# A change to a kernel

A Trainium2 kernel in raw Bass for eight cores. Each change is traced through the code before it is run; then its result is given, and at the end why.

## The inputs

From the reference program:

~~~python
kernel_name = 'mk_prb_d1_jaxref_2048_062567'
def setup_inputs(seed: int = 0):
    np.random.seed(seed)
    _w = jnp.asarray
    def _L0_attn_setup():
        import jax, jax.numpy as jnp
        import numpy as np
        N_HEAD = 16
        RMS_EPS = 1.1920929e-07
        def _rotate_half(u):
            u1 = u[..., ::2]
            u2 = u[..., 1::2]
            return jnp.stack((-u2, u1), axis=-1).reshape(u.shape)
        def _rope_sin_cos(T, D):
            inv_freq = 1.0 / 10000.0 ** (jnp.arange(0, D, 2, dtype=jnp.float32) / D)
            t = jnp.arange(T, dtype=jnp.float32)
            freqs = t[:, None] * inv_freq[None, :]
            sin = jnp.repeat(jnp.sin(freqs), 2, axis=-1)
            cos = jnp.repeat(jnp.cos(freqs), 2, axis=-1)
            return (sin[None, None], cos[None, None])
        def _rms_norm(u):
            return u * jax.lax.rsqrt(jnp.mean(u * u, axis=-1, keepdims=True) + RMS_EPS)
        key = jax.random.key(seed)
        k1, k2, k3 = jax.random.split(key, 3)
        B, T, C = (2, 2048, 2048)
        x = jax.random.normal(k1, (B, T, C), dtype=jnp.float32)
        W_qkv = jax.random.normal(k2, (3 * C, C), dtype=jnp.float32) * 0.02
        W_o = jax.random.normal(k3, (C, C), dtype=jnp.float32) * 0.02
        return {'x': x, 'W_qkv': W_qkv, 'W_o': W_o}
    _L0_attn_in = _L0_attn_setup()
    def _L0_ffn_setup():
        import jax, jax.numpy as jnp
        import numpy as np
        NUM_EXPERTS = 32
        TOP_K = 4
        HIDDEN = 2048
        INTER = 768
        key = jax.random.key(seed)
        k1, k2, k3, k4 = jax.random.split(key, 4)
        hidden_states = jax.random.normal(k1, (4, 512, HIDDEN), dtype=jnp.float32)
        gate = jax.random.normal(k2, (HIDDEN, NUM_EXPERTS), dtype=jnp.float32) * 0.02
        gate_up_proj = jax.random.normal(k3, (NUM_EXPERTS, HIDDEN, 2 * INTER), dtype=jnp.float32) * 0.02
        down_proj = jax.random.normal(k4, (NUM_EXPERTS, INTER, HIDDEN), dtype=jnp.float32) * 0.02
        return {'hidden_states': hidden_states, 'gate': gate, 'gate_up_proj': gate_up_proj, 'down_proj': down_proj}
    _L0_ffn_in = _L0_ffn_setup()
    _d = {
        "L0_attn_x": _L0_attn_in["x"],
        "L0_attn_W_qkv": _L0_attn_in["W_qkv"],
        "L0_attn_W_o": _L0_attn_in["W_o"],
        "L0_ffn_gate": _L0_ffn_in["gate"],
        "L0_ffn_gate_up_proj": _L0_ffn_in["gate_up_proj"],
        "L0_ffn_down_proj": _L0_ffn_in["down_proj"],
    }
    _x0 = _d["L0_attn_x"]
    _d["L0_attn_x"] = jax.random.normal(jax.random.fold_in(jax.random.key(seed), 1), (4, 2048, 2048), dtype=_x0.dtype)
    del _x0
    return _d
~~~

## The kernel

This version passes the check below. Parts that the changes do not touch are left out, as marked.

~~~python
import numpy as np
import ml_dtypes
import concourse.bass as bass
import concourse.mybir as mybir
from concourse.bass_utils import run_bass_kernel_spmd
F32 = mybir.dt.float32
BF16 = mybir.dt.bfloat16
U32 = mybir.dt.uint32
I32 = mybir.dt.int32
AF = mybir.ActivationFunctionType
ALU = mybir.AluOpType
AX = mybir.AxisListType
P = 128
D = 2048
H = 16
HD = 128
TOWN = 1024
TSEQ = 2048
NE = 32
FI = 768
KD = D // P
KF = FI // P
NT = TOWN // P
NTS = TSEQ // P
NB = 2 * NE
NPC = 6
PW = 6144
# ... lines 28 to 34 stand in the diff
SB_TOP = 229344
def attention_steps():
# ... lines 37 to 47 left out
def expert_steps():
    out = [("TX", 0, 0)]
    for e in range(NE):
# ... lines 51 to 58 left out
                ("HT", m, 0), piece_step(m, 4), piece_step(x, 2)]
        if e + 1 < NE:
# ... lines 61 to 67 stand in the diff
    every = [i for i, st in enumerate(exp) if st[0] != "TX"]
    slots, ends = every[:-SPARE], every[-NT:]
    out, pos = list(att[:LEAD]), LEAD
# ... lines 71 to 81 left out
SCHED = schedule()
ENTS = [(g, half * NT + i, max(0, (i - 4 * g) * P), i >= 4 * g)
        for g in range(2) for i in range(4 * g + 4) for half in range(2)]
ENTS = [en for g in range(2) for en in ENTS if en[0] == g]
# ... lines 86 to 93 left out
        for half in range(2):
            m["LN", i, half] = (nm % 4, nm // 4)
            nm += 1
    for kind, u, v in SCHED:
# ... lines 98 to 120 left out
MU, AU, AF_COUNT = bank_uses()
GU_ORDER = [(u, v) for kind, u, v in SCHED if kind == "GU"]
def build_nc():
    nc = bass.Bass("TRN2", target_bir_lowering=False)
    x_d = nc.dram_tensor("x_tiles", [NTS, P, D], F32, kind="ExternalInput")
    watt_d = nc.dram_tensor("watt", [64, P, 2048], F32, kind="ExternalInput")
# ... lines 127 to 141 stand in the diff
        esz = {BF16: 2, F32: 4, U32: 4, I32: 4}[dtype]
        nbytes = int(np.prod(shape[1:])) * esz
        assert SB_BASE + off + nbytes <= SB_TOP, (name, off, nbytes)
        return nc.alloc_sbuf_tensor_at(name, shape, dtype, offset=SB_BASE + off)
    xnT = at("xnT", [P, KD * TSEQ], BF16, 0)
    resid = at("resid", [P, NT * D], F32, 0)
    RING = 65536
    ring = [at(f"ring{i}", [P, PW], BF16, RING + i * 12288) for i in range(NR)]
    WR = RING + NR * 12288
    wring = [at(f"wring{i}", [P, 2048], BF16, WR + i * 4096) for i in range(NW)]
    AT = WR + NW * 4096
    vbuf = at("vbuf", [P, NTS * 256], BF16, AT)
# ... lines 154 to 161 left out
    rope = at("rope_sb", [P, 2 * TSEQ], BF16, AT + 25600)
# ... lines 163 to 165 left out
    M0 = C0 + 2048
    xT = [at(f"xT{i}", [P, D], BF16, M0 + i * 4096) for i in range(2)]
    yb = [at(f"yb{i}", [P, D // 2], F32, M0 + 8192 + i * 4096) for i in range(2)]
    xg = at("xg", [P, D], BF16, M0 + 16384)
    hb = [at(f"hb{i}", [P, FI], BF16, M0 + 20480 + i * 1536) for i in range(2)]
    hT = at("hT", [P, FI], BF16, M0 + 23552)
    gs = [at(f"gs{i}", [P, 192], F32, M0 + 25088 + i * 768) for i in range(2)]
    sl = [at(f"sl{i}", [P, 192], F32, M0 + 26624 + i * 768) for i in range(2)]
# ... lines 174 to 182 stand in the diff
    identb = at("identb", [P, P], BF16, C1)
    permb = at("permb", [P, P], BF16, C1 + 256)
# ... lines 185 to 196 stand in the diff
    r_eq = at("r_eq", [P, 256], F32, RT + 1024)
    r_c = at("r_c", [P, 256], F32, RT + 2048)
    r_oh = [at(f"r_oh{j}", [P, 256], F32, RT + 3072 + 1024 * j) for j in range(4)]
# ... lines 200 to 211 left out
    r_xe = at("r_xe", [P, 32], F32, RT + 9856)
    r_v = at("r_v", [P, 256], F32, RT + 9984)
    r_v4 = at("r_v4", [P, 32], F32, RT + 11008)
# ... lines 215 to 220 stand in the diff
    PA = [ES.enter_context(nc.psum_tensor(f"PA{i}", [P, 512], F32)) for i in range(4)]
    PMb = [t[:].bitcast(BF16) for t in PM]
    sem = lambda n: ES.enter_context(nc.semaphore(n))
    m_full = [sem(f"m_full{i}") for i in range(4)]
    m_free = [sem(f"m_free{i}") for i in range(4)]
    a_full = [sem(f"a_full{i}") for i in range(4)]
    a_free = [sem(f"a_free{i}") for i in range(4)]
    c_const = sem("c_const")
    c_rope = sem("c_rope")
    c_id = sem("c_id")
    c_fc = sem("c_fc")
# ... lines 232 to 238 stand in the diff
    rt_ex = sem("rt_ex")
    rt_m = sem("rt_m")
# ... lines 241 to 249 stand in the diff
    sum_dve = sem("sum_dve")
    sq_act = sem("sq_act")
# ... lines 252 to 269 left out
    def xcols(k, c0, n):
        return xnT[:, k * TSEQ + c0: k * TSEQ + c0 + n]
    def x_half(half, i):
        return xnT[:].rearrange("p (k t) -> p k t", t=TSEQ)[:, 8 * half:8 * half + 8, i * P:(i + 1) * P]
# ... lines 274 to 280 stand in the diff
        if kind == "W":
            return 48 + 4 * u + v
# ... lines 283 to 291 left out
    def m_read(engine, *key):
        bank, n = MU[key]
        engine.wait_ge(m_free[bank], n + 1)
    def a_filled(engine, *key):
        engine.wait_ge(a_full[AU[key][0]], AF_COUNT[key])
    def a_read(engine, *key):
        bank, n = AU[key]
        engine.wait_ge(a_free[bank], n + 1)
    def pe_ln(tensor, i):
        tensor.wait_ge(ln_out, i + 1)
        for half in range(2):
            bank, n = MU["LN", i, half]
            if n:
# ... lines 305 to 330 stand in the diff
        if tt == 0:
            for w in (w0, w0 + 1):
                tensor.wait_ge(w_in[w % NW], w_count(w))
        if n:
            tensor.wait_ge(a_free[bank], n)
        for s in range(2):
            for k in range(KD):
                mm = tensor.matmul(out=PA[bank][:, s * 256:(s + 1) * 256],
                                   lhsT=xcols(k, (2 * tt + s) * P, P),
                                   rhs=wring[(w0 + k // 8) % NW][:, (k % 8) * 256:(k % 8 + 1) * 256],
                                   start=(k == 0), stop=(k == KD - 1))
        mm.then_inc(a_full[bank], 1)
# ... lines 343 to 346 left out
    def pe_ssq(tensor, h, t):
        bank, n = AU["SS", h, t]
        if n:
            tensor.wait_ge(a_free[bank], n)
# ... lines 351 to 361 left out
        bank, n = AU["Q", h, t]
# ... lines 363 to 370 left out
        g, kt, c0, masked = ENTS[t]
# ... lines 372 to 403 left out
        bank, n = AU["W", og, tb]
# ... lines 405 to 415 left out
        for half in range(2):
# ... lines 417 to 430 left out
    def pe_gu(tensor, b, i):
# ... lines 432 to 435 left out
        bank, n = MU["GU", b, i]
        tensor.wait_ge(m_free[bank], n)
        for k in range(KD):
            mm = tensor.matmul(out=PM[bank][:, 0:384], lhsT=xT[b % 2][:, k * P:(k + 1) * P],
                               rhs=buf[:, k * 384:(k + 1) * 384], start=(k == 0), stop=(k == KD - 1))
        mm.then_inc(m_full[bank], 1)
    def pe_ht(tensor, b):
        for i in range(4):
            m_read(tensor, "GU", b, i)
        bank, n = MU["HT", b, 0]
        tensor.wait_ge(m_free[bank], n)
# ... lines 447 to 449 left out
        tr.then_inc(m_full[bank], 1)
    def pe_dn(tensor, b, i):
# ... lines 452 to 454 left out
        for c in range(2):
            bank, n = MU["DN", b, 2 * i + c]
            tensor.wait_ge(m_free[bank], n)
            for j in range(KF):
                mm = tensor.matmul(out=PM[bank][:], lhsT=hT[:, j * P:(j + 1) * P],
                                   rhs=buf[:, j * 1024 + c * 512: j * 1024 + (c + 1) * 512],
                                   start=(j == 0), stop=(j == KF - 1))
# ... lines 462 to 479 stand in the diff
                pe_q(tensor, u, v)
            elif kind == "QP":
# ... lines 482 to 503 left out
    def act_rstd(scalar, h, t):
        bank, n = AU["SS", h, t]
        a_filled(scalar, "SS", h, t)
        scalar.activation(out=rbln[:], in_=PA[bank][:], func=AF.Ln,
                          bias=fconst[:, 1:2], scale=1.0 / HD).then_inc(a_free[bank], 1)
# ... lines 509 to 520 left out
        bank, n = AU["Q", h, t]
        a_filled(scalar, "Q", h, t)
        scalar.copy(out=q_sb[t % 2][:], in_=PA[bank][:]).then_inc(qk_ev, 1)
    def act_s(scalar, h, c):
        if 2 * c == GEND[0] + 1:
            act_sf(scalar, h, 0)
        for t in (2 * c, 2 * c + 1):
            g, kt, c0, masked = ENTS[t]
# ... lines 529 to 532 left out
            scalar.activation(out=attnT[t % 4][:, c0:512], in_=PA[bank][:, c0:512],
                              func=AF.Exp).then_inc(a_free[bank], 1)
    def act_sf(scalar, h, g):
        bank, n = AU["DE", h, g]
        scalar.wait_ge(av_pe, NEN * h + GEND[g] + 1)
        scalar.drain()
        scalar.activation(out=rbln[:], in_=PA[bank][:], func=AF.Ln).then_inc(a_free[bank], 1)
# ... lines 540 to 542 left out
        scalar.activation(out=rstd[:], in_=rbln[:], func=AF.Exp, scale=-1.0).then_inc(den_rb, 1)
    def act_gu(scalar, b, i, q):
# ... lines 545 to 552 left out
        scalar.activation(out=s[:], in_=s[:], func=AF.Exp, scale=-1.0).then_inc(silu_act, 1)
    def act_dn(scalar, b, i):
        bank, n = MU["DN", b, 2 * i]
# ... lines 556 to 563 stand in the diff
        scalar.dma_start(out=permb[:], in_=constb_d[1]).then_inc(c_const, 16)
# ... lines 565 to 610 stand in the diff
                act_q(scalar, u, v)
# ... lines 612 to 620 left out
            elif kind == "TX":
                bank, n = MU["TX", u, 1]
                scalar.wait_ge(m_full[bank], n + 1)
                scalar.copy(out=xT[u % 2][:, 8 * P:16 * P], in_=PMb[bank]).then_inc(m_free[bank], 1)
# ... lines 625 to 629 left out
        for s in range(2 * NT):
            half, tb = s // NT, s % NT
# ... lines 632 to 637 left out
    def v3(t, n=32):
        return t[:].rearrange("p (a b) -> p a b", b=n)
    def inner(ap, shape):
        return ap.unsqueeze(2).to_broadcast(shape)
    def outer(ap, shape):
        return ap.unsqueeze(1).to_broadcast(shape)
    def route_top4(vector):
        s832 = [P, 8, 32]
        iota = rtc[:, 0:32]
# ... lines 647 to 675 left out
        for tb in range(NT):
            vector.drain()
            add = vector.tensor_tensor(out=r_mc[:, (tb + 1) * 32:(tb + 2) * 32], in0=r_mc[:, tb * 32:(tb + 1) * 32],
                                       in1=r_m[:, tb * 32:(tb + 1) * 32], op=ALU.add)
        add.then_inc(rt_m, 1)
        vector.tensor_reduce(out=r_s[:], in_=m4, axis=AX.X, op=ALU.add)
# ... lines 682 to 688 stand in the diff
        s832 = [P, 8, 32]
# ... lines 690 to 770 left out
        vector.tensor_scalar(out=r_i[3][:], in0=r_i[1][:], scalar1=127, scalar2=None, op0=ALU.bitwise_and)
        vector.drain()
# ... lines 773 to 799 stand in the diff
        vector.drain()
        vector.tensor_tensor(out=qa[t % 2][:], in0=q_sb[t % 2][:], in1=rope[:, tg * 512:(tg + 1) * 512],
                             op=ALU.mult)
    def dve_rot(vector, h, t):
        tg = t if t < 2 else t - 2
        bank, n = AU["Q", h, t]
        vector.wait_ge(perm_pe, 6 * h + t + 1)
        vector.tensor_tensor(out=qb[:], in0=PA[bank][:], in1=rope[:, TSEQ + tg * 512:TSEQ + (tg + 1) * 512],
                             op=ALU.mult).then_inc(a_free[bank], 1)
        vector.drain()
        vector.tensor_add(out=qa[t % 2][:], in0=qa[t % 2][:], in1=qb[:]).then_inc(sum_dve, 1)
    def dve_norm(vector, h, t):
        dst, c0 = (qf, t * 512) if t < 2 else (kf, (t - 2) * 512)
        vector.wait_ge(ss_rstd, 6 * h + t + 1)
        vector.drain()
        vector.tensor_tensor(out=dst[:, c0:c0 + 512], in0=qa[t % 2][:], in1=rstd[:],
                             op=ALU.mult).then_inc(qk_out, 1)
# ... lines 817 to 822 left out
    def dve_s(vector, h, c):
        for t in (2 * c, 2 * c + 1):
            g, kt, c0, masked = ENTS[t]
            if masked:
                half = kt // NT
                bank, n = AU["SC", h, t]
                vector.wait_ge(a_free[bank], n + 1)
                vector.tensor_mul(out=attnT[t % 4][:, c0:c0 + P], in0=attnT[t % 4][:, c0:c0 + P],
                                  in1=maskm[:, half * P:(half + 1) * P]).then_inc(mk_dve, 1)
    def dve_sf(vector, h, g):
        bank, n = AU["AV", h, g]
# ... lines 834 to 836 left out
        vector.tensor_tensor(out=atst[g][:], in0=PA[bank][:], in1=rstd[:],
                             op=ALU.mult).then_inc(a_free[bank], 1)
    def dve_gate(vector, b, i, q):
        bank, n = MU["GU", b, i]
        vector.wait_ge(m_full[bank], n + 1)
        vector.tensor_scalar(out=gs[q % 2][:], in0=PM[bank][:, 0:192], scalar1=-80.0, scalar2=None,
                             op0=ALU.max).then_inc(gs_dve, 1)
    def dve_hidden(vector, b, i, q):
        bank, n = MU["GU", b, i]
# ... lines 846 to 849 left out
        vector.tensor_tensor(out=hb[b % 2][:, i * 192:(i + 1) * 192], in0=gs[q % 2][:],
                             in1=PM[bank][:, 192:384], op=ALU.mult).then_inc(m_free[bank], 1)
    def dve_dn(vector, b, i):
        bank, n = MU["DN", b, 2 * i + 1]
# ... lines 854 to 862 stand in the diff
        vector.drain()
        cols = slice(tb * D + og * 512, tb * D + og * 512 + 512)
        vector.tensor_tensor(out=resid[:, cols], in0=resid[:, cols], in1=PA[bank][:],
                             op=ALU.add).then_inc(a_free[bank], 1)
    def dve_sum(vector, s):
        half, tb = s // NT, s % NT
        vector.wait_ge(y4_in[s % 3], 16 * (s // 3 + 1))
# ... lines 870 to 888 stand in the diff
                elif late[0] == "QS":
                    dve_norm(vector, late[1], 5)
                else:
# ... lines 892 to 897 stand in the diff
                dve_norm(vector, u, 4)
# ... lines 899 to 915 left out
            elif kind == "TX":
                bank, n = MU["TX", u, 0]
                vector.wait_ge(m_full[bank], n + 1)
                vector.tensor_copy(out=xT[u % 2][:, 0:8 * P], in_=PMb[bank]).then_inc(m_free[bank], 1)
# ... lines 920 to 923 left out
            elif kind == "HT":
                bank, n = MU["HT", u, 0]
                vector.wait_ge(m_full[bank], n + 1)
                vector.tensor_copy(out=hT[:], in_=PMb[bank][:, 0:FI]).then_inc(m_free[bank], 1)
            elif kind == "DN":
                dve_dn(vector, u, v)
    bound = {}
    def load_piece(gpsimd, n):
        e, i = n // NPC, n % NPC
        if e == NE - 1 and i >= 4:
            gpsimd.indirect_dma_start(
                out=ring[n % NR][:], out_offset=None, in_=wall_d[:],
                in_offset=bass.IndirectOffsetOnAxis(ap=widx[:, i * 33 + NE:i * 33 + NE + 1], axis=0),
                bounds_check=bound[NE * NPC * P], oob_is_err=False).then_inc(r_in[n % NR], 16)
        else:
            gpsimd.dma_start(out=ring[n % NR][:],
                             in_=wall_d[n * P:(n + 1) * P, :]).then_inc(r_in[n % NR], 16)
    def load_other(gpsimd, n):
        e, i = n // NPC, n % NPC
        gpsimd.indirect_dma_start(
            out=ring[n % NR][:], out_offset=None, in_=wall_d[:],
            in_offset=bass.IndirectOffsetOnAxis(ap=widx[:, i * 33 + e:i * 33 + e + 1], axis=0),
            bounds_check=bound[NE * NPC * P], oob_is_err=False).then_inc(rx_in[n % NR], 16)
    def load_w(gpsimd, w):
        gpsimd.dma_start(out=wring[w % NW][:], in_=watt_d[w]).then_inc(w_in[w % NW], 16)
# ... lines 949 to 961 stand in the diff
        buf, landed, count = wo_buffer(j)
        gpsimd.dma_start(out=buf[:], in_=watt_d[48 + j]).then_inc(landed, 16)
    def w_ended(kind, u, v):
        if kind == "V" and v == NTS // 2 - 1:
            return [w_piece("V", u, 0), w_piece("V", u, 1)]
        if kind == "Q" and v in (1, 5):
# ... lines 968 to 1004 stand in the diff
            if kind in ("V", "Q", "W"):
# ... lines 1006 to 1014 left out
            elif kind == "TX":
                bank, n = MU["TX", u, 1]
                if u + 1 < NB:
                    gpsimd.wait_ge(m_full[bank], n + 1)
                    gather_x(gpsimd, u + 1)
            elif kind in ("GU", "DN"):
                piece = NPC * (u // 2) + (v if kind == "GU" else 4 + v)
                bank, n = MU[("GU", u, v) if kind == "GU" else ("DN", u, 2 * v + 1)]
                gpsimd.wait_ge(m_full[bank], n + 1)
# ... lines 1024 to 1033 left out
            scatter_y(gpsimd, late[0], late[1])
    def run_sync(sync):
# ... lines 1036 to 1046 stand in the diff
                sync.dma_start(out=ao_d[h][:, g * 512:(g + 1) * 512], in_=atst[g][:]).then_inc(at_st[g], 16)
        sync.dma_start(out=resid[:].rearrange("p (tb d) -> p tb d", d=D),
                       in_=x_d[:].rearrange("tb p d -> p tb d")[:, 0:NT, :]).then_inc(res_in, 16)
# ... lines 1050 to 1053 left out
        bank, n = MU["DN", NB - 1, 3]
        sync.wait_ge(m_full[bank], n + 1)
        sync.wait_ge(y_sc[0], 16 * NB)
        for s in range(2 * NT):
            half, tb = s // NT, s % NT
            if s == 2:
                sync.wait_ge(y_sc[1], 16 * NB)
# ... lines 1061 to 1075 left out
def _host_tables():
# ... lines 1077 to 1079 left out
    rope, masks = {}, {}
    for par in (0, 1):
        blocks = [2 * b + par for b in range(NT)] + [2 * b + 1 - par for b in range(NT)]
        pos = np.concatenate([np.arange(B * P, (B + 1) * P) for B in blocks]).astype(np.float64)
        fr = invr[:, None] * pos[None, :]
        rope[par] = np.stack([np.cos(fr), np.sin(fr)]).astype(ml_dtypes.bfloat16)
        masks[par] = np.stack([tri, np.full((P, P), float(par), dtype=np.float32)]).astype(ml_dtypes.bfloat16)
# ... lines 1087 to 1090 left out
    constb = np.stack([np.eye(P, dtype=np.float32), perm, np.ones((P, P), dtype=np.float32),
                       (np.arange(P)[:, None] < np.arange(P)[None, :]).astype(np.float32)]).astype(ml_dtypes.bfloat16)
    fconst = np.tile(np.array([[LN_EPS, RMS_EPS, -0.5 * np.log(HD), 0.0, 1.0, 0.0, 0.0, 0.0]],
                              dtype=np.float32), (P, 1))
# ... lines 1095 to 1098 left out
    return np.ascontiguousarray(np.concatenate([w, d], axis=1)).reshape(NE * NPC * P, PW)
# ... lines 1100 to 1112 left out
def _route_tables():
    rtc = np.zeros((P, 64), dtype=np.float32)
# ... lines 1115 to 1127 stand in the diff
    watt = _attention_pieces(np.asarray(L0_attn_W_qkv, dtype=np.float32), np.asarray(L0_attn_W_o, dtype=np.float32))
# ... lines 1129 to 1135 stand in the diff
        s, par = c // 2, c % 2
# ... lines 1137 to 1144 stand in the diff
    in_maps = make_in_maps(L0_attn_x, L0_attn_W_qkv, L0_attn_W_o, L0_ffn_gate,
                           L0_ffn_gate_up_proj, L0_ffn_down_proj)
# ... lines 1147 to 1149 left out
    for c in range(8):
        s, par = c // 2, c % 2
# ... lines 1152 to 1155 left out
~~~

## The check

Each version is built for the chip and then run in the instruction-level simulator with its race detector on. The run must end, and the outputs must be finite and agree with the reference within bounds. A version can fail by a data race, a semaphore race, a deadlock, NaN or inf, wrong values, a read of memory that it has not written, or a refusal by the build. The simulator fills memory that was never written with NaN and refuses most reads of bytes that still belong to an earlier tile. The race detector takes semaphore waits and drains, with what follows from them, as order. Queue order serves between TensorE's matmuls and transposes, except in the row-tile case below; on another engine it does not order a compute instruction's write after an earlier compute instruction's read, whatever the distance. It also counts as data races, when nothing orders them, two engines on one PSUM bank and 32-partition quadrant, reads included; two matmuls from different row tiles of one tiling mode into one bank and quadrant; and two Pool instructions in which different Q7 cores both read or both write the same 16 partitions, the cores being counted from each operand's start partition. A wait on an engine's compute instruction covers its earlier compute instructions. Most reads of SBUF or PSUM bytes last written under another tensor's name are refused, padding included.

## Change 1, to the kernel above

~~~diff
--- before.py
+++ after.py
@@ -28,7 +28,10 @@
 NR = 5
 NW = 4
 NX = 7
+XBUF = [0, 1, 2, 3, 4, 5, 6, 0, 1, 2, 4, 5, 6, 0, 1, 2]
+NTMP = 7
 FAR = 1 << 20
+FAR_TOK = 1 << 18
 LN_EPS = 1e-5
 RMS_EPS = 1.1920929e-07
 SB_BASE = 16512
@@ -61,7 +64,7 @@
             out.append(("TX", m + 2, 0))
         out += [piece_step(m, 5), piece_step(x, 3)]
     return out + [("HT", NB - 1, 0), piece_step(NB - 1, 4), piece_step(NB - 1, 5)]
-LEAD = 16
+LEAD = 4
 SPARE = 22
 def schedule():
     att, exp, wo = attention_steps(), expert_steps(), output_steps()
@@ -127,15 +130,13 @@
     gate_d = nc.dram_tensor("gate", [D, 32], F32, kind="ExternalInput")
     wall_d = nc.dram_tensor("wall", [NE * NPC * P, PW], F32, kind="ExternalInput")
     rtc_d = nc.dram_tensor("rtc", [P, 64], F32, kind="ExternalInput")
-    tokc_d = nc.dram_tensor("tokc", [P, 128], U32, kind="ExternalInput")
-    tab0_d = nc.dram_tensor("tab0", [P * NB, 4], U32, kind="ExternalInput")
+    routec_d = nc.dram_tensor("routec", [P, 192], BF16, kind="ExternalInput")
     rope_d = nc.dram_tensor("rope", [2, P, TSEQ], BF16, kind="ExternalInput")
     mask_d = nc.dram_tensor("maskm", [2, P, P], BF16, kind="ExternalInput")
     constb_d = nc.dram_tensor("constb", [4, P, P], BF16, kind="ExternalInput")
     fconst_d = nc.dram_tensor("fconst", [P, 8], F32, kind="ExternalInput")
     ao_d = nc.dram_tensor("ao_scr", [H, P, TOWN], BF16)
     xn_d = nc.dram_tensor("xn_scr", [TOWN, D], BF16)
-    tab_d = nc.dram_tensor("tab_scr", [P * NB, 4], U32)
     y4_d = [nc.dram_tensor(f"y4_scr{i}", [4 * TOWN, D // 2], F32) for i in range(2)]
     out_d = nc.dram_tensor("out", [NT, P, D], F32, kind="ExternalOutput")
     def at(name, shape, dtype, off):
@@ -174,9 +175,9 @@
     y4b = [at(f"y4b{i}", [P, 2 * D], F32, off) for i, off in enumerate((RING, RING + 16384, M0))]
     wend = [at(f"wend{i}", [P, 2048], BF16, RING + 32768 + i * 4096) for i in range(7)]
     xstage = [at(f"xstage{i}", [P, D], F32, off) for i, off in enumerate(
-        (M0, M0 + 8192, AT, AT + 25600, RING + 36864, RING + 45056, RING + 53248))]
+        (M0 + 8192, M0, AT + 25600, AT, RING + 36864, RING + 45056, RING + 53248))]
     xn_tmp = [at(f"xn_tmp{i}", [P, D], BF16, off) for i, off in enumerate(
-        (M0 + 16384, M0 + 20480, WR + 8192, WR + 12288))]
+        (M0 + 16384, M0 + 20480, WR + 8192, WR + 12288, RING + 24576, RING + 28672, RING + 32768))]
     lnst = [at(f"lnst{i}", [P, 24], F32, C0 + i * 96) for i in range(2)]
     lnrow = [at(f"lnrow{i}", [P, 8], F32, C0 + 256 + i * 32) for i in range(4)]
     C1 = M0 + 28160
@@ -185,12 +186,12 @@
     onesb2d = at("onesb2d", [P, P], BF16, C1 + 512)
     trib = at("trib", [P, P], BF16, C1 + 768)
     maskm = at("maskm_sb", [P, 2 * P], BF16, C1 + 1024)
-    tabS = at("tabS", [P, 4 * NB], U32, C1 + 1536)
+    tabS = at("tabS", [P, 2 * NB], U32, C1 + 1536)
     widx = at("widx", [P, 6 * 33], U32, C1 + 2560)
     rtc = at("rtc_sb", [P, 64], F32, C1 + 3360)
     fconst = at("fconst_sb", [P, 8], F32, C1 + 3680)
-    pay = at("pay", [P, 128], U32, C1 + 3712)
-    rowi = at("rowi", [P, 32], U32, C1 + 4224)
+    routec = at("routec_sb", [P, 192], BF16, C1 + 3712)
+    w4 = at("w4", [P, 32], F32, C1 + 4096)
     gateb = at("gateb", [P, KD * 32], BF16, C1 + 4352)
     RT = AT + 8192
     r_w = at("r_w", [P, 256], F32, RT)
@@ -215,6 +216,11 @@
     r_i = [at(f"r_i{i}", [P, 32], I32, RT + 11136 + 128 * i) for i in range(4)]
     r_f = [at(f"r_f{i}", [P, 32], F32, RT + 11648 + 128 * i) for i in range(4)]
     r_big = at("r_big", [P, 1024], F32, RT + 12288)
+    t_pl = [at(f"t_pl{i}", [P, 1024], BF16, off) for i, off in enumerate((RT, RT + 12288))]
+    t_bl = [at(f"t_bl{i}", [P, 512], BF16, off) for i, off in enumerate((RT + 2048, RT + 14336))]
+    t_val = [at(f"t_val{i}", [P, 1024], BF16, off) for i, off in enumerate((RT + 3072, RT + 15360))]
+    t_i = [at(f"t_i{i}", [P, NB], I32, RT + 5120 + 256 * i) for i in range(2)]
+    t_f = [at(f"t_f{i}", [P, NB], F32, RT + 5632 + 256 * i) for i in range(3)]
     from contextlib import ExitStack
     ES = ExitStack()
     PM = [ES.enter_context(nc.psum_tensor(f"PM{i}", [P, 512], F32)) for i in range(4)]
@@ -232,7 +238,7 @@
     x_in = [sem(f"x_in{i}") for i in range(NX)]
     ln_mean = sem("ln_mean")
     ln_out = sem("ln_out")
-    xs_st = [sem(f"xs_st{i}") for i in range(4)]
+    xs_st = [sem(f"xs_st{i}") for i in range(NTMP)]
     gate_in = sem("gate_in")
     rt_pe = sem("rt_pe")
     rt_sub = sem("rt_sub")
@@ -241,9 +247,8 @@
     rk_pe = sem("rk_pe")
     rt_tab = sem("rt_tab")
     rt_in = sem("rt_in")
-    tab_pre = sem("tab_pre")
-    tab_sc = sem("tab_sc")
-    tab_in = sem("tab_in")
+    tab_dve = sem("tab_dve")
+    tab_pe = sem("tab_pe")
     w_in = [sem(f"w_in{i}") for i in range(NW)]
     qk_ev = sem("qk_ev")
     perm_pe = sem("perm_pe")
@@ -274,7 +279,18 @@
     def half_in(bank):
         return PMb[bank].rearrange("p (k t) -> p k t", t=P)
     def ln_evac_act(i, half):
-        return i >= NT or (half == 1 and i % 2 == 1)
+        return i >= NT or half == 1
+    ACT_STATS = (10, 12, 13, 14, 15)
+    def ln_mean_count(i):
+        return sum(1 for j in range(i + 1) if j not in ACT_STATS)
+    def tmp_of(i):
+        return i if i < NTMP else 1 + (i - NTMP) % 3
+    def before(of, i):
+        return max((j for j in range(i) if of(j) == of(i)), default=None)
+    def x_count(i):
+        return 16 * sum(1 for j in range(i + 1) if XBUF[j] == XBUF[i])
+    def xs_count(i):
+        return 16 * sum(1 for j in range(min(i + 1, NT)) if tmp_of(j) == tmp_of(i))
     def w_piece(kind, u, v):
         if kind == "V":
             return 6 * u + v
@@ -305,26 +321,35 @@
                 tensor.wait_ge(m_free[bank], n)
             for k in range(8):
                 tr = tensor.transpose(out=PMb[bank][:, k * P:(k + 1) * P],
-                                      in_=xn_tmp[i % 4][:, (8 * half + k) * P:(8 * half + k + 1) * P],
+                                      in_=xn_tmp[tmp_of(i)][:, (8 * half + k) * P:(8 * half + k + 1) * P],
                                       identity=identb[:])
             tr.then_inc(m_full[bank], 1)
     def pe_x_ready(tensor, i):
         for half in range(2):
             m_read(tensor, "LN", i, half)
-    def pe_logits(tensor):
-        tensor.wait_ge(gate_in, 16)
-        for tb in range(NT):
-            for k in range(KD):
-                mm = tensor.matmul(out=PA[3][:, tb * 32:(tb + 1) * 32], lhsT=xcols(k, tb * P, P),
-                                   rhs=gateb[:, k * 32:(k + 1) * 32],
-                                   start=(k == 0), stop=(k == KD - 1))
-        mm.then_inc(rt_pe, 1)
+    def pe_logits(tensor, tb):
+        if tb == 0:
+            tensor.wait_ge(gate_in, 16)
+        pe_x_ready(tensor, tb)
+        for k in range(KD):
+            mm = tensor.matmul(out=PA[3][:, tb * 32:(tb + 1) * 32], lhsT=xcols(k, tb * P, P),
+                               rhs=gateb[:, k * 32:(k + 1) * 32],
+                               start=(k == 0), stop=(k == KD - 1))
+        if tb == NT - 1:
+            mm.then_inc(rt_pe, 1)
     def pe_ranks(tensor):
         tensor.wait_ge(rt_m, 1)
         tensor.matmul(out=PA[2][:, 0:256], lhsT=trib[:], rhs=r_m[:], start=True, stop=False)
         tensor.matmul(out=PA[2][:, 0:256], lhsT=onesb2d[:], rhs=r_mc[:, 0:256], start=False, stop=True)
         tensor.matmul(out=PA[2][:, 256:288], lhsT=onesb2d[:], rhs=r_mc[:, 256:288],
                       start=True, stop=True).then_inc(rk_pe, 1)
+    def pe_table(tensor, c):
+        tensor.wait_ge(tab_dve, c + 1)
+        for m in range(8):
+            mm = tensor.matmul(out=PA[3][:, 256:384], lhsT=t_pl[c % 2][:, m * P:(m + 1) * P],
+                               rhs=t_val[c % 2][:, m * P:(m + 1) * P],
+                               start=(c == 0 and m == 0), stop=(c == 3 and m == 7))
+        mm.then_inc(tab_pe, 1)
     def pe_v(tensor, p, tt):
         bank, n = AU["V", p, tt]
         w0 = w_piece("V", p, 0)
@@ -462,18 +487,29 @@
             mm.then_inc(m_full[bank], 1)
     def run_tensor(tensor):
         tensor.wait_ge(c_id, 16)
-        for i in range(NTS):
+        for i in range(NT):
             pe_ln(tensor, i)
-            if i == 9:
-                pe_x_ready(tensor, 6)
-                pe_x_ready(tensor, 7)
-                pe_logits(tensor)
-            if i == 11:
-                tensor.wait_ge(c_const, 16 * 4)
-                pe_ranks(tensor)
+            if i >= 1:
+                pe_logits(tensor, i - 1)
+        pe_logits(tensor, NT - 1)
+        pe_v(tensor, 0, 0)
+        pe_ln(tensor, 8)
+        pe_v(tensor, 0, 1)
+        pe_ln(tensor, 9)
+        tensor.wait_ge(c_const, 16 * 4)
+        pe_ranks(tensor)
+        pe_v(tensor, 0, 2)
+        pe_ln(tensor, 10)
+        pe_v(tensor, 0, 3)
+        pe_ln(tensor, 11)
+        pe_ln(tensor, 12)
+        for c in range(4):
+            pe_table(tensor, c)
+        for i in range(13, NTS):
+            pe_ln(tensor, i)
         pe_x_ready(tensor, NTS - 2)
         pe_x_ready(tensor, NTS - 1)
-        for kind, u, v in SCHED:
+        for kind, u, v in SCHED[LEAD:]:
             if kind == "V":
                 pe_v(tensor, u, v)
             elif kind == "Q":
@@ -556,8 +592,45 @@
         scalar.wait_ge(m_full[bank], n + 1)
         if b >= 1:
             scalar.wait_ge(y_sc[i], 16 * b)
-        scalar.activation(out=yb[i][:, 0:512], in_=PM[bank][:], func=AF.Copy,
-                          scale=tabS[:, 4 * b + 2:4 * b + 3].bitcast(F32)).then_inc(m_free[bank], 1)
+        scalar.copy(out=yb[i][:, 0:512], in_=PM[bank][:]).then_inc(m_free[bank], 1)
+    def act_v(scalar, p, tt):
+        bank, n = AU["V", p, tt]
+        a_filled(scalar, "V", p, tt)
+        scalar.copy(out=vbuf[:, tt * 512:(tt + 1) * 512], in_=PA[bank][:]).then_inc(a_free[bank], 1)
+    def act_ln(scalar, i):
+        row, x, tmp = lnrow[i % 4], xstage[XBUF[i]], xn_tmp[tmp_of(i)]
+        prev = before(tmp_of, i)
+        if prev is not None:
+            bank, n = MU["LN", prev, 1]
+            scalar.wait_ge(m_full[bank], n + 1)
+            if prev < NT:
+                scalar.wait_ge(xs_st[tmp_of(i)], xs_count(prev))
+        if i in ACT_STATS:
+            scalar.wait_ge(x_in[XBUF[i]], x_count(i))
+            scalar.drain()
+            scalar.activation(out=tmp[:], in_=x[:], func=AF.Copy, accum_out=row[:, 0:1])
+            scalar.drain()
+            scalar.activation(out=row[:, 2:3], in_=row[:, 0:1], func=AF.Copy, scale=-1.0 / D)
+            scalar.drain()
+            scalar.activation(out=tmp[:], in_=x[:], func=AF.Square, bias=row[:, 2:3], accum_out=row[:, 1:2])
+            scalar.drain()
+            scalar.activation(out=row[:, 3:4], in_=row[:, 1:2], func=AF.Ln, bias=fconst[:, 0:1], scale=1.0 / D)
+        else:
+            scalar.wait_ge(ln_mean, ln_mean_count(i))
+            scalar.activation(out=row[:, 3:4], in_=row[:, 1:2], func=AF.Ln, bias=fconst[:, 0:1])
+        scalar.drain()
+        scalar.activation(out=row[:, 3:4], in_=row[:, 3:4], func=AF.Exp, scale=-0.5)
+        scalar.drain()
+        scalar.activation(out=row[:, 4:5], in_=row[:, 2:3], func=AF.Copy, scale=row[:, 3:4])
+        scalar.drain()
+        scalar.activation(out=tmp[:], in_=x[:], func=AF.Identity,
+                          bias=row[:, 4:5], scale=row[:, 3:4]).then_inc(ln_out, 1)
+    def act_ln_evac(scalar, i):
+        for half in range(2):
+            if ln_evac_act(i, half):
+                bank, n = MU["LN", i, half]
+                scalar.wait_ge(m_full[bank], n + 1)
+                scalar.copy(out=x_half(half, i), in_=half_in(bank)).then_inc(m_free[bank], 1)
     def run_scalar(scalar):
         scalar.dma_start(out=trib[:], in_=constb_d[3]).then_inc(c_const, 16)
         scalar.dma_start(out=onesb2d[:], in_=constb_d[2]).then_inc(c_const, 16)
@@ -565,46 +638,31 @@
         scalar.dma_start(out=maskm[:].rearrange("p (j t) -> p j t", t=P),
                          in_=mask_d[:].rearrange("j p t -> p j t")).then_inc(c_const, 16)
         scalar.dma_start(out=rtc[:], in_=rtc_d[:]).then_inc(rt_in, 16)
-        scalar.dma_start(out=pay[:], in_=tokc_d[:]).then_inc(rt_in, 16)
-        scalar.dma_start(out=tab_d[:], in_=tab0_d[:]).then_inc(tab_pre, 16)
+        scalar.dma_start(out=routec[:], in_=routec_d[:]).then_inc(rt_in, 16)
         scalar.wait_ge(c_fc, 16)
-        for i in range(NTS + 1):
-            if i < NTS:
-                row = lnrow[i % 4]
-                scalar.wait_ge(ln_mean, i + 1)
-                scalar.activation(out=row[:, 3:4], in_=row[:, 1:2], func=AF.Ln, bias=fconst[:, 0:1])
-                scalar.drain()
-                scalar.activation(out=row[:, 3:4], in_=row[:, 3:4], func=AF.Exp, scale=-0.5)
-                scalar.drain()
-                scalar.activation(out=row[:, 4:5], in_=row[:, 2:3], func=AF.Copy, scale=row[:, 3:4])
-                if i >= 4:
-                    bank, n = MU["LN", i - 4, 1]
-                    scalar.wait_ge(m_full[bank], n + 1)
-                    if i - 4 < NT:
-                        scalar.wait_ge(xs_st[i % 4], 16 * ((i - 4) // 4 + 1))
-                scalar.drain()
-                scalar.activation(out=xn_tmp[i % 4][:], in_=xstage[i % NX][:], func=AF.Identity,
-                                  bias=row[:, 4:5], scale=row[:, 3:4]).then_inc(ln_out, 1)
-                if i < NT:
-                    scalar.wait_ge(ln_out, i + 1)
-                    scalar.dma_start(out=xn_d[i * P:(i + 1) * P, :], in_=xn_tmp[i % 4][:]).then_inc(xs_st[i % 4], 16)
-                if i == NTS - 2:
-                    scalar.dma_start(out=rope[:, 0:TSEQ], in_=rope_d[0]).then_inc(c_rope, 16)
-                    scalar.dma_start(out=rope[:, TSEQ:2 * TSEQ], in_=rope_d[1]).then_inc(c_rope, 16)
-            for half in range(2):
-                if i >= 1 and ln_evac_act(i - 1, half):
-                    bank, n = MU["LN", i - 1, half]
-                    scalar.wait_ge(m_full[bank], n + 1)
-                    scalar.copy(out=x_half(half, i - 1), in_=half_in(bank)).then_inc(m_free[bank], 1)
-            if i == 11:
+        for i in range(NTS):
+            act_ln(scalar, i)
+            if i < NT:
+                scalar.wait_ge(ln_out, i + 1)
+                scalar.dma_start(out=xn_d[i * P:(i + 1) * P, :], in_=xn_tmp[tmp_of(i)][:]
+                                 ).then_inc(xs_st[tmp_of(i)], 16)
+            if i >= 1 and i != NT:
+                act_ln_evac(scalar, i - 1)
+            if i == NT - 1:
+                act_ln_evac(scalar, i)
+            if i == NT:
                 scalar.wait_ge(rt_sub, 1)
                 scalar.activation(out=r_w[:], in_=r_w[:], func=AF.Exp).then_inc(rt_ex, 1)
+            if 9 <= i < 9 + LEAD:
+                act_v(scalar, 0, i - 9)
+        scalar.wait_ge(ln_out, NTS)
+        scalar.dma_start(out=rope[:, 0:TSEQ], in_=rope_d[0]).then_inc(c_rope, 16)
+        scalar.dma_start(out=rope[:, TSEQ:2 * TSEQ], in_=rope_d[1]).then_inc(c_rope, 16)
+        act_ln_evac(scalar, NTS - 1)
         q = 0
-        for kind, u, v in SCHED:
+        for kind, u, v in SCHED[LEAD:]:
             if kind == "V":
-                bank, n = AU["V", u, v]
-                a_filled(scalar, "V", u, v)
-                scalar.copy(out=vbuf[:, v * 512:(v + 1) * 512], in_=PA[bank][:]).then_inc(a_free[bank], 1)
+                act_v(scalar, u, v)
             elif kind == "Q":
                 if (u, v) == (0, 0):
                     scalar.wait_ge(rt_tab, 1)
@@ -682,7 +740,7 @@
         vector.drain()
         vector.reciprocal(out=r_s[:], in_=r_s[:])
         vector.drain()
-        vector.tensor_tensor(out=pay[:].bitcast(F32).rearrange("p (a j f) -> p a j f", j=4, f=4)[:, :, :, 2],
+        vector.tensor_tensor(out=w4[:].rearrange("p (a j) -> p a j", j=4),
                              in0=m4, in1=inner(r_s[:], [P, 8, 4]), op=ALU.mult)
         vector.tensor_scalar(out=r_e4[:], in0=r_e4[:], scalar1=64.0, scalar2=None, op0=ALU.add)
     def route_places(vector):
@@ -773,27 +831,62 @@
         vector.tensor_tensor(out=r_f[2][:], in0=r_f[1][:], in1=r_f[2][:], op=ALU.add)
         vector.tensor_copy(out=r_f[0][:], in_=r_i[3][:])
         vector.drain()
-        vector.scalar_tensor_tensor(out=rowi[:], in0=r_f[0][:], scalar=float(NB), in1=r_f[2][:],
-                                    op0=ALU.mult, op1=ALU.add).then_inc(rt_tab, 1)
-    def dve_ln(vector, i):
-        if i < NTS:
-            row = lnrow[i % 4]
-            vector.wait_ge(x_in[i % NX], 16 * (i // NX + 1))
-            if i >= 4:
-                vector.wait_ge(ln_out, i - 3)
-            for c in range(4):
-                vector.bn_stats(out=lnst[i % 2][:, 6 * c:6 * c + 6], in_=xstage[i % NX][:, c * 512:(c + 1) * 512])
+    def route_table(vector):
+        s8 = [P, 8, 2, NB]
+        iota, values = routec[:, 64:192], routec[:, 0:64].rearrange("p (m c) -> p m c", c=2)
+        for c in range(4):
+            if c >= 2:
+                vector.wait_ge(tab_pe, c - 1)
+            m0 = 8 * c
+            vector.tensor_tensor(out=v3(t_pl[c % 2], P), in0=outer(iota, [P, 8, P]),
+                                 in1=inner(r_f[0][:, m0:m0 + 8], [P, 8, P]), op=ALU.is_equal)
+            vector.tensor_tensor(out=v3(t_bl[c % 2], NB), in0=outer(iota[:, 0:NB], [P, 8, NB]),
+                                 in1=inner(r_f[2][:, m0:m0 + 8], [P, 8, NB]), op=ALU.is_equal)
             vector.drain()
-            vector.bn_aggr(out=row[:, 0:2], in_=lnst[i % 2][:])
-            vector.drain()
-            vector.tensor_scalar(out=row[:, 2:3], in0=row[:, 0:1], scalar1=-1.0, scalar2=None,
-                                 op0=ALU.mult).then_inc(ln_mean, 1)
-        if i >= 2:
-            for half in range(2):
-                if not ln_evac_act(i - 2, half):
-                    bank, n = MU["LN", i - 2, half]
-                    vector.wait_ge(m_full[bank], n + 1)
-                    vector.tensor_copy(out=x_half(half, i - 2), in_=half_in(bank)).then_inc(m_free[bank], 1)
+            vector.tensor_tensor(out=t_val[c % 2][:].rearrange("p (m c b) -> p m c b", c=2, b=NB),
+                                 in0=v3(t_bl[c % 2], NB).unsqueeze(2).to_broadcast(s8),
+                                 in1=values[:, m0:m0 + 8, :].unsqueeze(3).to_broadcast(s8),
+                                 op=ALU.mult).then_inc(tab_dve, 1)
+        vector.wait_ge(tab_pe, 4)
+        vector.drain()
+        c0, c1 = PA[3][:, 256:256 + NB], PA[3][:, 256 + NB:256 + 2 * NB]
+        vector.tensor_copy(out=t_i[0][:], in_=c1)
+        vector.tensor_scalar(out=t_f[0][:], in0=c0, scalar1=1.0, scalar2=-float(FAR_TOK), op0=ALU.min, op1=ALU.mult)
+        vector.tensor_scalar(out=t_f[1][:], in0=c1, scalar1=32.0, scalar2=None, op0=ALU.mult)
+        vector.drain()
+        vector.tensor_scalar(out=t_i[1][:], in0=t_i[0][:], scalar1=3, scalar2=None, op0=ALU.bitwise_and)
+        vector.tensor_tensor(out=t_f[1][:], in0=t_f[1][:], in1=c0, op=ALU.add)
+        vector.drain()
+        vector.tensor_tensor(out=t_f[1][:], in0=t_f[1][:], in1=t_f[0][:], op=ALU.add)
+        vector.drain()
+        vector.tensor_copy(out=t_f[0][:], in_=t_i[1][:])
+        vector.drain()
+        vector.scalar_tensor_tensor(out=t_f[1][:], in0=t_f[0][:], scalar=-32.0, in1=t_f[1][:], op0=ALU.mult, op1=ALU.add)
+        vector.drain()
+        vector.scalar_tensor_tensor(out=t_f[2][:], in0=t_f[1][:], scalar=4.0, in1=t_f[0][:], op0=ALU.mult, op1=ALU.add)
+        vector.drain()
+        vector.tensor_scalar(out=tabS[:, NB:2 * NB], in0=t_f[2][:], scalar1=float(4 * (FAR_TOK - 1)), scalar2=None,
+                             op0=ALU.add)
+        vector.tensor_scalar(out=tabS[:, 0:NB], in0=t_f[1][:], scalar1=float(FAR_TOK - 1), scalar2=None,
+                             op0=ALU.add).then_inc(rt_tab, 1)
+    def dve_stats(vector, i):
+        row, x = lnrow[i % 4], xstage[XBUF[i]]
+        vector.wait_ge(x_in[XBUF[i]], x_count(i))
+        if i >= 4:
+            vector.wait_ge(ln_out, i - 3)
+        for c in range(4):
+            vector.bn_stats(out=lnst[i % 2][:, 6 * c:6 * c + 6], in_=x[:, c * 512:(c + 1) * 512])
+        vector.drain()
+        vector.bn_aggr(out=row[:, 0:2], in_=lnst[i % 2][:])
+        vector.drain()
+        vector.tensor_scalar(out=row[:, 2:3], in0=row[:, 0:1], scalar1=-1.0, scalar2=None,
+                             op0=ALU.mult).then_inc(ln_mean, 1)
+    def dve_ln_evac(vector, i):
+        for half in range(2):
+            if not ln_evac_act(i, half):
+                bank, n = MU["LN", i, half]
+                vector.wait_ge(m_full[bank], n + 1)
+                vector.tensor_copy(out=x_half(half, i), in_=half_in(bank)).then_inc(m_free[bank], 1)
     def dve_cos(vector, h, t):
         tg = t if t < 2 else t - 2
         vector.wait_ge(qk_ev, 6 * h + t + 1)
@@ -854,9 +947,7 @@
         vector.wait_ge(m_full[bank], n + 1)
         if b >= 1:
             vector.wait_ge(y_sc[i], 16 * b)
-        vector.tensor_scalar(out=yb[i][:, 512:1024], in0=PM[bank][:],
-                             scalar1=tabS[:, 4 * b + 2:4 * b + 3].bitcast(F32), scalar2=None,
-                             op0=ALU.mult).then_inc(m_free[bank], 1)
+        vector.tensor_copy(out=yb[i][:, 512:1024], in_=PM[bank][:]).then_inc(m_free[bank], 1)
     def dve_w(vector, og, tb):
         bank, n = AU["W", og, tb]
         a_filled(vector, "W", og, tb)
@@ -870,19 +961,25 @@
         cols = slice(tb * D + half * 1024, tb * D + half * 1024 + 1024)
         for j in range(4):
             vector.drain()
-            add = vector.tensor_tensor(out=resid[:, cols], in0=resid[:, cols],
-                                       in1=y4b[s % 3][:, j * 1024:(j + 1) * 1024], op=ALU.add)
+            add = vector.scalar_tensor_tensor(out=resid[:, cols], in0=y4b[s % 3][:, j * 1024:(j + 1) * 1024],
+                                              scalar=w4[:, 4 * tb + j:4 * tb + j + 1], in1=resid[:, cols],
+                                              op0=ALU.mult, op1=ALU.add)
         add.then_inc(cmb_dve, 1)
     def run_vector(vector):
-        for i in range(12):
-            dve_ln(vector, i)
+        for i in range(NT):
+            dve_stats(vector, i)
+            if i >= 2:
+                dve_ln_evac(vector, i - 2)
+        dve_stats(vector, 8)
+        dve_ln_evac(vector, NT - 2)
+        dve_ln_evac(vector, NT - 1)
+        dve_stats(vector, 9)
         route_top4(vector)
-        for i in range(12, NTS):
-            dve_ln(vector, i)
+        dve_stats(vector, 11)
         route_places(vector)
-        vector.wait_ge(c_rope, 32)
+        route_table(vector)
         q, late, sums = 0, None, 0
-        for kind, u, v in SCHED:
+        for kind, u, v in SCHED[LEAD:]:
             if late is not None:
                 if late[0] == "GU":
                     dve_hidden(vector, late[1], late[2], q - 1)
@@ -892,6 +989,8 @@
                     dve_sf(vector, late[1], late[2])
                 late = None
             if kind == "Q":
+                if (u, v) == (0, 0):
+                    vector.wait_ge(c_rope, 32)
                 dve_q(vector, u, v)
             elif kind == "QP":
                 dve_rot(vector, u, 5)
@@ -949,13 +1048,13 @@
     def gather_x(gpsimd, b):
         gpsimd.indirect_dma_start(
             out=xg[:], out_offset=None, in_=xn_d[:],
-            in_offset=bass.IndirectOffsetOnAxis(ap=tabS[:, 4 * b:4 * b + 1], axis=0),
+            in_offset=bass.IndirectOffsetOnAxis(ap=tabS[:, b:b + 1], axis=0),
             bounds_check=bound[TOWN], oob_is_err=False).then_inc(xg_in, 16)
     def scatter_y(gpsimd, b, i):
         m_read(gpsimd, "DN", b, 2 * i)
         m_read(gpsimd, "DN", b, 2 * i + 1)
         gpsimd.indirect_dma_start(
-            out=y4_d[i][:], out_offset=bass.IndirectOffsetOnAxis(ap=tabS[:, 4 * b + 1:4 * b + 2], axis=0),
+            out=y4_d[i][:], out_offset=bass.IndirectOffsetOnAxis(ap=tabS[:, NB + b:NB + b + 1], axis=0),
             in_=yb[i][:], in_offset=None,
             bounds_check=bound[4 * TOWN], oob_is_err=False).then_inc(y_sc[i], 16)
     def load_wo(gpsimd, j):
@@ -968,37 +1067,35 @@
             return [w_piece("Q" if v == 1 else "K", u, 0)]
         return []
     def run_gpsimd(gpsimd):
-        for rows in (TOWN, 4 * TOWN, P * NB, NE * NPC * P):
+        for rows in (TOWN, 4 * TOWN, NE * NPC * P):
             bound[rows] = gpsimd.to_reg(rows - 1)
         gpsimd.dma_start(out=gateb[:].rearrange("p (k o) -> p k o", o=32),
                          in_=gate_d[:].rearrange("(k p) o -> p k o", p=P)).then_inc(gate_in, 16)
-        gpsimd.wait_ge(x_in[7 % NX], 16 * 2)
+        gpsimd.wait_ge(x_in[XBUF[6]], x_count(6))
         load_w(gpsimd, 0)
         load_w(gpsimd, 1)
-        for n in range(3):
-            load_piece(gpsimd, n)
+        load_piece(gpsimd, 0)
+        load_piece(gpsimd, 1)
+        bank, n = MU["LN", 6, 1]
+        gpsimd.wait_ge(m_full[bank], n + 1)
+        for i in range(4, 7):
+            gpsimd.wait_ge(xs_st[i], xs_count(i))
+        load_piece(gpsimd, 2)
+        gpsimd.wait_ge(ln_out, 12)
+        load_piece(gpsimd, 3)
         gpsimd.wait_ge(ln_out, 13)
-        load_piece(gpsimd, 3)
-        gpsimd.wait_ge(ln_out, 14)
         load_piece(gpsimd, 4)
-        gpsimd.wait_ge(tab_pre, 16)
+        for i in range(NT):
+            gpsimd.wait_ge(xs_st[tmp_of(i)], xs_count(i))
         gpsimd.wait_ge(rt_tab, 1)
-        for m in range(32):
-            gpsimd.indirect_dma_start(
-                out=tab_d[:], out_offset=bass.IndirectOffsetOnAxis(ap=rowi[:, m:m + 1], axis=0),
-                in_=pay[:, 4 * m:4 * m + 4], in_offset=None,
-                bounds_check=bound[P * NB], oob_is_err=False).then_inc(tab_sc, 16)
+        gather_x(gpsimd, 0)
         for half in range(2):
             bank, n = MU["LN", NTS - 1, half]
             gpsimd.wait_ge(m_full[bank], n + 1)
         load_w(gpsimd, 2)
         load_w(gpsimd, 3)
-        gpsimd.wait_ge(tab_in, 16)
-        for i in range(4):
-            gpsimd.wait_ge(xs_st[i], 16 * (NT // 4))
-        gather_x(gpsimd, 0)
         late = None
-        for kind, u, v in SCHED:
+        for kind, u, v in SCHED[LEAD:]:
             if late is not None and kind not in ("TX", "HT"):
                 scatter_y(gpsimd, late[0], late[1])
                 late = None
@@ -1036,11 +1133,10 @@
         sync.dma_start(out=fconst[:], in_=fconst_d[:]).then_inc(c_fc, 16)
         sync.dma_start(out=identb[:], in_=constb_d[0]).then_inc(c_id, 16)
         for i in range(NTS):
-            if i >= NX:
-                sync.wait_ge(ln_out, i - NX + 1)
-            sync.dma_start(out=xstage[i % NX][:], in_=x_d[i]).then_inc(x_in[i % NX], 16)
-        sync.wait_ge(tab_sc, 16 * 32)
-        sync.dma_start(out=tabS[:], in_=tab_d[:].rearrange("(p b) f -> p (b f)", p=P)).then_inc(tab_in, 16)
+            prev = before(lambda j: XBUF[j], i)
+            if prev is not None:
+                sync.wait_ge(ln_out, prev + 1)
+            sync.dma_start(out=xstage[XBUF[i]][:], in_=x_d[i]).then_inc(x_in[XBUF[i]], 16)
         for h in range(H):
             for g in range(2):
                 a_read(sync, "AV", h, g)
@@ -1115,13 +1211,11 @@
     rtc[:, 0:32] = np.arange(32)
     rtc[:, 32] = np.arange(P)
     rtc[:, 33] = (NE - 1) * NPC * P + np.arange(P)
-    t = (np.arange(NT)[None, :, None] * P + np.arange(P)[:, None, None]) * np.ones((1, 1, 4), dtype=np.int64)
-    tokc = np.zeros((P, NT, 4, 4), dtype=np.uint32)
-    tokc[..., 0] = t
-    tokc[..., 1] = 4 * t + np.arange(4)
-    tab0 = np.zeros((P * NB, 4), dtype=np.uint32)
-    tab0[:, 0:2] = FAR
-    return rtc, tokc.reshape(P, 128), tab0
+    routec = np.zeros((P, 192), dtype=np.float32)
+    routec[:, 0:64:2] = np.arange(1, P + 1)[:, None]
+    routec[:, 1:64:2] = np.arange(32)
+    routec[:, 64:192] = np.arange(P)
+    return rtc, routec.astype(ml_dtypes.bfloat16)
 def make_in_maps(L0_attn_x, L0_attn_W_qkv, L0_attn_W_o, L0_ffn_gate,
                  L0_ffn_gate_up_proj, L0_ffn_down_proj):
     x = np.ascontiguousarray(np.asarray(L0_attn_x, dtype=np.float32))
@@ -1129,7 +1223,7 @@
     gate = np.ascontiguousarray(np.asarray(L0_ffn_gate, dtype=np.float32))
     wall = _expert_pieces(np.asarray(L0_ffn_gate_up_proj, dtype=np.float32),
                           np.asarray(L0_ffn_down_proj, dtype=np.float32))
-    rtc, tokc, tab0 = _route_tables()
+    rtc, routec = _route_tables()
     rope, masks, constb, fconst = _host_tables()
     in_maps = []
     for c in range(8):
@@ -1137,8 +1231,8 @@
         xs = x[s].reshape(NTS, P, D)
         blocks = [2 * b + par for b in range(NT)] + [2 * b + 1 - par for b in range(NT)]
         in_maps.append(dict(
-            x_tiles=np.ascontiguousarray(xs[blocks]), watt=watt, gate=gate, wall=wall, rtc=rtc, tokc=tokc,
-            tab0=tab0, rope=rope[par], maskm=masks[par], constb=constb, fconst=fconst))
+            x_tiles=np.ascontiguousarray(xs[blocks]), watt=watt, gate=gate, wall=wall, rtc=rtc, routec=routec,
+            rope=rope[par], maskm=masks[par], constb=constb, fconst=fconst))
     return in_maps
 def kernel(L0_attn_x, L0_attn_W_qkv, L0_attn_W_o, L0_ffn_gate,
            L0_ffn_gate_up_proj, L0_ffn_down_proj):
~~~

### Trace

1. The diff, in order.
   - New `XBUF`, `NTMP = 7`, `FAR_TOK = 1 << 18`; `LEAD` goes from 16 to 4.
   - `tokc`, `tab0`, `tab_scr` go; `routec` (BF16, 192 columns) comes.
   - `xstage` slots are permuted; `xn_tmp` grows to seven.
   - `tabS` shrinks; `pay`/`rowi` become `routec`/`w4`; scratch `t_pl`, `t_bl`, `t_val`, `t_i`, `t_f` is added.
   - Semaphores: `xs_st` has seven, `tab_dve`/`tab_pe` replace the table DMA semaphores.
   - PE: logits per tile, `pe_table` in `PA[3]`, early `pe_v`. ACT: `act_ln` with statistics for five tiles, early `act_v`.
   - DVE: `route_table`, split LN code, `c_rope` wait moved. DN copies lose their scale; `dve_sum` applies `w4`.
   - Pool and SP: new waits; gather and scatter use the new table columns.

2. New byte ranges. `tabS` is 512 B at C1+1536, ending at 2048. `routec` covers 3712..4096, `w4` 4096..4224, `gateb` starts at 4352. Scratch set 0: `t_pl` RT..2048, `t_bl` to 3072, `t_val` to 5120, `t_i` to 5632, `t_f` to 6400. Set 1: 12288..14336, 15360, 17408. RT+17408 = AT+25600, where `xstage[2]` begins. `r_f` at 11648..12160 is outside both sets, so its inputs survive.

3. Input slots. XBUF is 0..6, then 0,1,2,4,5,6,0,1,2 for tiles 7 to 15. Tile 7 waits `ln_out` 1, tile 10 waits 5, tile 13 (previous 7) waits 8, tile 15 waits 10. `x_count(13)` is 48. A DVE reader is covered because ACT waits `ln_mean` before `ln_out`. DVE statistics run 0..9 and 11, and `ln_mean_count` gives 9, 10, 11 for tiles 8, 9, 11: consistent.

4. `xn_tmp`: tiles 7, 8, 9 take 1, 2, 3, then the three repeat. Tile 7 waits LN 1's second `m_full` and `xs_st[1]` 16; tile 10 waits LN 7 and 32; tile 13 follows 10, with no DMA. Both readers are covered.

5. Do Pool loads land on live bytes? `ring[2]` is RING+24576..36864, exactly `xn_tmp[4..6]`: Pool waits LN 6's `m_full` and `xs_st[4..6]` at 16. `ring[3]` covers `xstage[4]` and part of 5, last tiles 10 and 11: `ln_out` 12. `ring[4]` covers the rest of 5 and 6, last tile 12: `ln_out` 13. `load_w` 2 and 3 replace `xn_tmp[2]`, `[3]` after both LN 15 `m_full` waits. All held back.

6. Early `act_v` writes vbuf at AT, formerly `xstage[3]`, which only tile 3 uses. ACT has waited `ln_out` through 8 by then, which covers its own read and, through `ln_mean`, DVE's. Rope lands on `xstage[2]`, last tile 15, after `wait_ge(ln_out, NTS)`. xT sits on `xstage[1]`, last tile 14; the PE's TX follows `pe_x_ready(15)`, hence ACT's later evacuation. No live bytes here.

7. Does the new interleaving hang? ACT at i=7 does LN 7, evacuates 6 and 7, then LN 8, then waits `rt_sub`. DVE evacuates 6 and 7 before statistics 9 and routing, so logits 7 complete. After exp, `rt_m` frees `pe_ranks`. PE has by then done V0, LN 8, V1, LN 9; ACT i=9 evacuates 8 and V0, i=10 evacuates 9 and V1. ACT 11 needs DVE statistics 11, which follow top-4. PE runs V2, LN 10, V3, LN 11, LN 12; LN 12 needs `ln_out` 13 and LN 10 free, both available. The tables need only DVE. ACT 14 evacuates 13 after them. No cycle.

8. ACT statistics. Each step has a drain between producer and consumer; Copy sums into column 0, -1/D gives the negated mean, Square with that bias sums squares, Ln uses scale 1/D and epsilon. `row` of tile 10 is `lnrow[2]`, last used by tile 6 and read by ACT alone before. Ordered.

9. `route_table`. Initial reads of `r_f` follow the drain that stands before the removed `rowi` line. Chunk 0 uses set 0, chunk 1 set 1; chunk 2 waits `tab_pe` 1, chunk 3 waits 2. `t_bl` reuse is covered by chunk 1's drain and the `tab_pe` chain. PE gets 8 matmuls per chunk, start at (0,0), stop at (3,7), N=128 into columns 256..384: one bank. The start clears the logits' bits, not data, and `rt_m` already follows the logit read.

10. Arithmetic. For a filled slot c0 = p+1, c1 = m = 4·tb+j. t_f[1] = 32m + p+1 - FAR_TOK - 32j = 128·tb+p+1-FAR_TOK, and adding FAR_TOK-1 gives the token. The second column gives 4·token+j. An empty slot gives 262143 and 1048572, both over their bounds; times 4096 B the latter stays under 2^32. All values are exact: integers up to 128 in bf16, up to 2^20 in fp32. Each DVE instruction takes one PSUM input, as the Trainium skill's PSUM page demands.

11. Do V steps collide with `PA[2]` ranks or `PA[3]`? `bank_uses` is left out. Before the change, DVE read `PA[2]` in `route_places` with nothing ordering V's unwaited first uses after it, and that version passes; so early V does not start in bank 2. For bank 3 the printed lines do not decide, but with LEAD 4 the first TX comes soon after V3 and makes PE wait for a gather issued after `rt_tab`, ordering the table reads before later bank uses. Nothing printed shows a collision.

12. Weights. `w4[:, 4*tb+j]` multiplies y4b's j-th 1024 columns, rows 4·token+j: matching. `rt_in` still gets two increments of 16. The hidden wait must already cover both DMAs, since `pay` was overwritten after its DMA. `gather_x(0)` waits every `xs_st` count and `rt_tab`; `xg` replaces `xn_tmp[0]`, used only by tile 0 and read by PE well before LN 6. Closed.

13. Forecast. No fault follows from the printed lines. The riskiest new access is the DVE read of the table in `PA[3]` beside early V and later PE work. `vector.wait_ge(tab_pe, 4)` orders its start, while the gather behind `rt_tab` orders what follows TX; hidden bank choices are the remaining risk. A pass is expected.

Verdict before the run: it passes the check (chance of passing: 78 in 100).

### Result

The version passed the check. It also gave the right result on a Trainium2 chip.

## Why change 1 passed

A near version failed with a data race:

~~~text
RaceCondition: Single-core race (core 0)
READ(t_f0_166) without proper synchronization with prior op WRITE(t_f0_166) which is DVE instruction #200, but this READ is only synchronized with DVE instructions through #198.
Prior Instruction I-16601 : DVE TensorScalarPtr out=[dt.float32@t_f0_166_set:[[64, 128], [1, 64]]] in=[dt.float32@PA3_set+256:[[512, 128], [1, 64]], 1, -262144] op0=AluOpType.min reverse0=False op1=AluOpType.mult reverse1=False apply_transpose=False is_tensor_scalar_addr=False is_scalar_tensor_tensor=False is_tensor_tensor_scan=False negate_second_output=False 
[cut]
~~~

From that version to this one:

~~~diff
--- before.py
+++ after.py
@@ -853,8 +853,10 @@
         vector.tensor_copy(out=t_i[0][:], in_=c1)
         vector.tensor_scalar(out=t_f[0][:], in0=c0, scalar1=1.0, scalar2=-float(FAR_TOK), op0=ALU.min, op1=ALU.mult)
-        vector.scalar_tensor_tensor(out=t_f[1][:], in0=c1, scalar=32.0, in1=t_f[0][:], op0=ALU.mult, op1=ALU.add)
+        vector.tensor_scalar(out=t_f[1][:], in0=c1, scalar1=32.0, scalar2=None, op0=ALU.mult)
         vector.drain()
         vector.tensor_scalar(out=t_i[1][:], in0=t_i[0][:], scalar1=3, scalar2=None, op0=ALU.bitwise_and)
         vector.tensor_tensor(out=t_f[1][:], in0=t_f[1][:], in1=c0, op=ALU.add)
+        vector.drain()
+        vector.tensor_tensor(out=t_f[1][:], in0=t_f[1][:], in1=t_f[0][:], op=ALU.add)
         vector.drain()
         vector.tensor_copy(out=t_f[0][:], in_=t_i[1][:])
~~~

The easiest place to break was the address arithmetic at the end of `route_table`, where `t_f[0]` and `t_f[1]` are reused in place by back-to-back DVE instructions.

In the near version `t_f[0]` was written by the `op0=ALU.min, op1=ALU.mult` line, and the very next instruction, `scalar_tensor_tensor(... in0=c1, ... in1=t_f[0][:] ...)`, read it with no drain between. The message names that write, I-16601, as DVE instruction #200. The read was synchronized only through #198. The part of the message shown does not print the reader, but the lines leave only the `scalar_tensor_tensor`: every later read of `t_f[0]` comes after a drain.

This version puts `scalar1=32.0` into a `tensor_scalar` that does not touch `t_f[0]`. It adds `t_f[0]` only in a later `tensor_tensor`, two drains after the write. A further drain separates that add from `tensor_copy(out=t_f[0][:], in_=t_i[1][:])`, which overwrites it.

The deciding rule is the check's: on DVE, waits and drains count as order, and issue order does not make the read safe. The Trainium skill's VectorE page agrees: the automatic pipeline flush does not make a same-engine read-after-write safe, and stale reads were measured. The near version on a chip: not run.

The trace in hindsight. The forecast was right. One detail in step 8 is false: tile 6's `lnrow[2]` was not read by ACT alone, since `dve_stats` reads its column 0 on DVE. The order still holds, because that DVE read carries the `ln_mean` increment that ACT waits for at tile 6. The table places and tokens in step 10 recount correctly: 262143 and 1048572 for an empty slot, both beyond their bounds. Step 10, however, checked only the values of the `t_f` chain and never its drains, which is where the near version failed. Step 13 named the `PA[3]` read as riskiest instead. Step 11 rested on the left-out `bank_uses` and TX code, and step 12 guessed at the hidden `rt_in` wait. The result settles both doubts for this schedule: neither is a fault the checker finds, and the chip run gave the right result.

To carry over. When a change adds a chain of small VectorE instructions that reuse scratch tiles in place, go through it pair by pair and find a drain or wait between each write and the next read or overwrite of the same bytes, and between each read and the next overwrite of them. Checking the arithmetic alone does not cover this.
